# A change to a kernel

A Trainium2 kernel in raw Bass. Each change is traced through the code before it is run; then its result is given, and at the end why.

## The inputs

From the reference program:

~~~python
kernel_name = 'mk_seq_postln_d2_jaxref_r8_7576e4'
~~~

The reference program's inputs, by name, type and shape:

~~~text
L0_attn_x: float32 [2, 1024, 128]
L0_attn_W_K: float32 [16, 64, 128]
L0_attn_W_Q: float32 [16, 64, 128]
L0_attn_W_V: float32 [16, 64, 128]
L0_attn_W_O: float32 [128, 1024]
L0_ffn_W_r: float32 [128, 128]
L0_ffn_W_k: float32 [128, 128]
L0_ffn_W_v: float32 [128, 128]
L0_ffn_mu_r: float32 [128]
L0_ffn_mu_k: float32 [128]
L1_attn_bv_q: float32 [16, 8]
L1_attn_bv_k: float32 [16, 8]
L1_attn_bv_v: float32 [16, 8]
L1_ffn_Wr: float32 [128, 8]
L1_ffn_br: float32 [8]
L1_ffn_W1: float32 [8, 128, 128]
L1_ffn_b1: float32 [8, 128]
L1_ffn_W2: float32 [8, 128, 128]
L1_ffn_b2: float32 [8, 128]
~~~

## The kernel

This version passes the check below. Parts that the changes do not touch are left out, as marked.

~~~python
# ... lines 1 to 4 stand in the diff
ACT = mybir.ActivationFunctionType
AX = mybir.AxisListType
F32 = mybir.dt.float32
F32R = mybir.dt.float32r
BF16 = mybir.dt.bfloat16
P = 128
B = 2
T = 1024
NB = T // P
HALF = 512
PAIRS = 8
DH0 = 64
STEPS = B * PAIRS
# ... lines 18 to 28 left out
    at, users, free = {}, {}, 0
    before = {}
# ... lines 31 to 33 left out
        wide = 2 if isinstance(fill[1], tuple) and fill[1][0] >= 4 else 1
        at[fill] = [(free + n) % SLOTS for n in range(wide)]
        before[fill] = [(users[slot], n) for n, slot in enumerate(at[fill]) if slot in users]
# ... lines 37 to 47 left out
def softmax_attention(nc, psum, x_t, w_kq, w_v, tril, z_t, wo, w_o, w_o_loaded):
    with ExitStack() as ctx:
        def sb(name, shape, dt=F32):
            return ctx.enter_context(nc.sbuf_tensor("a0_" + name, shape, dt))
        def sem(name):
            return ctx.enter_context(nc.semaphore("a0_" + name))
# ... lines 54 to 63 left out
        V_SET = NB * 2 * P
# ... lines 65 to 88 left out
        exp_ready = sem("exp_ready")
# ... lines 90 to 152 left out
            def weigh(s, i):
                pe.wait_ge(v_scaled_ready, place(s, i) + 1)
                if PLACE[i] == 0 and s > 0:
                    pe.wait_ge(z_copied, s)
                w = (i + 1) * P
                for c0, c1 in ((0, min(w, HALF)), (HALF, w)):
                    if c1 <= c0:
                        continue
                    for h in range(2):
                        m = pe.matmul(z_acc[h * DH0:(h + 1) * DH0, c0:c1], v_scaled[i][:, h, :],
                                      e[h][i][:, c0:c1], start=(PLACE[i] == 0),
                                      stop=True, skip_group_check=True)
                m.then_inc(z_steps, 1)
# ... lines 166 to 223 left out
            def exponentials(s, i):
                for h in range(2):
                    act.wait_ge(min_ready, number(s, i, h) + 1)
                    nc.scalar.activation(e[h][i][:, :], e[h][i][:, :], ACT.Exp,
                                         bias=row_min[:, h, i:i + 1], scale=-1.0,
                                         accum_out=row_sum[:, h, i:i + 1]).then_inc(exp_ready, 1)
# ... lines 230 to 340 left out
GB = HALF // P
GROUPS = B * NB // GB
# ... lines 343 to 359 left out
def norm_root(nc, pool, norm, g, minus_half):
    shifted, square, inverse = norm["shifted"][g % 2], norm["square"][g % 2], norm["inverse"][g % 2]
    done, before = norm["root_steps"], g * ROOT_STEPS
    pool.wait_ge(norm["variance_ready"], (g + 1) * GB)
    nc.gpsimd.tensor_scalar(shifted[:, :], norm["moments"][g % 2][:, :, 1], EPS, None, ALU.add).then_inc(done, 1)
    pool.wait_ge(done, before + 1)
    nc.gpsimd.tensor_tensor(inverse[:, :], shifted[:, :], minus_half, ALU.pow).then_inc(done, 1)
    pool.wait_ge(done, before + 2)
    nc.gpsimd.tensor_tensor(square[:, :], inverse[:, :], inverse[:, :], ALU.mult).then_inc(done, 1)
    pool.wait_ge(done, before + 3)
    nc.gpsimd.tensor_tensor(square[:, :], square[:, :], shifted[:, :], ALU.mult).then_inc(done, 1)
    pool.wait_ge(done, before + 4)
    nc.gpsimd.tensor_scalar(square[:, :], square[:, :], -0.5, 1.5, ALU.mult, ALU.add).then_inc(done, 1)
    pool.wait_ge(done, before + 5)
    nc.gpsimd.tensor_tensor(inverse[:, :], inverse[:, :], square[:, :], ALU.mult).then_inc(norm["inverse_ready"], 1)
# ... lines 375 to 383 left out
QUAD = 4
QUADS = B * H1 // QUAD
PARTS = 4
# ... lines 387 to 393 left out
HIGH_HALF_FIRST = 2
RING1 = 6
BEHIND = 2
CHUNKS = [("q", 0), ("k", 0), ("q", 1), ("k", 1)]
STACK_AHEAD_AT = {5: ("q", 0), 6: ("k", 0), 8: ("q", 1)}
# ... lines 399 to 405 stand in the diff
        def sem(name):
            return ctx.enter_context(nc.semaphore("m_" + name))
        bank_a = [psum[:, g * HALF:(g + 1) * HALF] for g in range(GROUPS)]
# ... lines 409 to 411 left out
        def blocks(x):
            return x.rearrange("p (j d) -> p j d", j=GB)
        x2 = sb("x2", [P, B * NB, P])
        work = sb("work", [P, 8 * T])
# ... lines 416 to 420 left out
        mixed = [[in_work() for _ in range(2)] for _ in ("r", "k")]
        gate = [in_work() for _ in range(2)]
        y1 = [blocks(in_work()) for _ in range(2)]
# ... lines 424 to 429 stand in the diff
        w3 = sb("w3", [P, 3, P])
        cols = sb("cols", [P, 8])
# ... lines 432 to 434 left out
        xt_hi, xt_lo = sb("xt_hi", [P, B * T], F32R), sb("xt_lo", [P, B * T], F32R)
        q_stack = [sb(f"q{n}", [P, T], F32R) for n in range(2)]
        k_stack = [sb(f"k{n}", [P, T], F32R) for n in range(2)]
# ... lines 438 to 443 stand in the diff
        out_ready = sem("out_ready")
        x1_ready = sem("x1_ready")
# ... lines 446 to 473 left out
        attn_ready = sem("attn_ready")
# ... lines 475 to 480 stand in the diff
        ident, from_key_on = experts["consts"][:, P:2 * P], experts["consts"][:, 2 * P:3 * P]
        EXPERT_LOADS = len(experts["loads"])
        MU_R, MU_K, SQ, SK, OMR, OMK, SS = range(7)
        block = ctx.enter_context(nc.Block())
        def rows(g):
            return slice(g * GB, (g + 1) * GB)
# ... lines 487 to 498 left out
        def chunk_number(s, chunk):
            return s * len(CHUNKS) + CHUNKS.index(chunk)
        def chunk_bank(s, chunk):
            n = CHUNKS.index(chunk)
# ... lines 503 to 509 stand in the diff
                    eng.wait_ge(y3_ready, s)
            elif engine is nc.gpsimd:
# ... lines 512 to 520 stand in the diff
            engine.tensor_tensor(y3_part, out_rows, x2_part, ALU.add).then_inc(y3_ready, 1)
        @block.sync
        def _(sp):
            sp.dma_start(x1[:, :, :], x_rows).then_inc(x_loaded, 16)
            sp.dma_start(cols[:, 0:4], columns).then_inc(small_loaded, 16)
            sp.dma_start(choice[:, :, :, :, :], choices).then_inc(small_loaded, 16)
            sp.dma_start(sv[:, :], sign_v.partition_broadcast(P)).then_inc(small_loaded, 16)
            sp.dma_start(experts["consts"][:, :], experts["consts_dram"]).then_inc(small_loaded, 16)
            sp.dma_start(w3[:, :, :], w_rkv).then_inc(small_loaded, 16)
# ... lines 530 to 535 left out
        def _(pool):
# ... lines 537 to 551 left out
            norm_root(nc, pool, norm2, 3, minus_half)
            pool.wait_ge(last_part["setup_done"], 1)
            for s in range(QUADS - 1):
# ... lines 555 to 562 stand in the diff
            def project(g, half):
# ... lines 564 to 632 left out
            def scores(s, t):
# ... lines 634 to 641 left out
                for i, q0, width in CUTS[t]:
                    for j in range(QUAD):
                        r = slice(j * ROWS, (j + 1) * ROWS)
                        m = pe.matmul(slot_of(s, t, j // 2)[:, j % 2, col:col + width], k_stack[s % 2][r, i * P:(i + 1) * P],
                                      q_stack[s % 2][r, q0:q0 + width], start=True, stop=True)
# ... lines 647 to 653 stand in the diff
                    pe.wait_ge(stack_ready, (s + 1) * len(CHUNKS))
                if t == HIGH_HALF_FIRST:
                    pe.wait_ge(acc_read[1], s)
                n = tile_number(s, t)
                pe.wait_ge(attn_ready, 2 * n + 2)
                if t in DIAGONALS:
                    pe.wait_ge(masked_ready, masks_done(s, t))
                col = 0
                for i, q0, width in CUTS[t]:
                    for j in range(QUAD):
                        m = pe.matmul(acc[32 * j:32 * j + 32, q0:q0 + width], values[s % 2][:, i, j, :],
                                      a[n % RING1][:, j, col:col + width], start=((i, q0, width) in FIRST_TOUCH), stop=True, skip_group_check=True)
                    col += width
                m.then_inc(steps_done, 1)
            pe.wait_ge(choose_ready, 2)
            pe.wait_ge(split_ready, GROUPS)
            for chunk in CHUNKS:
                stack(0, chunk)
            for s in range(QUADS):
                for t in range(NT):
                    scores(s, t)
                    n = tile_number(s, t) - BEHIND
                    if n >= 0:
                        weigh(n // NT, n % NT)
                    if t in STACK_AHEAD_AT and s < QUADS - 1:
# ... lines 679 to 684 stand in the diff
        @block.scalar
        def _(act):
            def transposed1(g):
                act.wait_ge(x1t_psum, g + 1)
                b, t0 = g // 2, g % 2 * HALF
                nc.scalar.activation(x1t[:, b, 1 + t0:1 + t0 + HALF], bank_b[g], ACT.Copy).then_inc(x1t_ready, 1)
# ... lines 691 to 721 left out
            def attention(s, t, pair):
# ... lines 723 to 726 left out
                nc.scalar.activation(a[n % RING1][:, 2 * pair:2 * pair + 2, 0:width_of(t)], slot_of(s, t, pair), ACT.Sigmoid,
# ... lines 728 to 733 stand in the diff
        @block.vector
        def _(dve):
            def sign(out, x, tmp, n):
# ... lines 737 to 739 left out
                nc.vector.tensor_tensor(out, out, tmp, ALU.subtract).then_inc(signs_ready, 1)
# ... lines 741 to 827 left out
            def stacked(s, chunk):
                dve.wait_ge(stack_psum, chunk_number(s, chunk) + 1)
                what, half = chunk
                to = (q_stack if what == "q" else k_stack)[s % 2][:, half * HALF:half * HALF + HALF]
                nc.vector.tensor_copy(to, chunk_bank(s, chunk)).then_inc(stack_ready, 1)
            def turn(s, half):
                dve.wait_ge(steps_done, tile_number(s, NT - 1 if half else LOW_HALF_DONE) + 1)
                if half == 0 and s > 1:
                    dve.wait_ge(rows_ready, (s - 1) * MOVES)
                cut = slice(half * HALF, (half + 1) * HALF)
                nc.vector.transpose(squares[s % 2][:, cut], acc[:, cut]).then_inc(acc_read[half], 1)
            def statistics3(g):
                dve.wait_ge(y3_ready, (g // (GROUPS // B) + 1) * (QUADS // B))
# ... lines 841 to 849 stand in the diff
                dve.wait_ge(w1_high, 1)
                nc.vector.tensor_tensor(experts["w1_lo"][:, :], experts["w1"][:, :],
                                        experts["w1_hi"][:, :].bitcast(F32), ALU.subtract)
            dve.wait_ge(values_zeroed, 2)
            for chunk in CHUNKS:
# ... lines 855 to 887 stand in the diff
def expert_buffers(nc, ctx, z_t, consts, w_router, b_router, w1, b1, w2, b2):
    def sb(name, shape, dt=F32):
        return ctx.enter_context(nc.sbuf_tensor("e_" + name, shape, dt))
    x = {"consts": sb("consts", [P, 3 * P + E1]), "consts_dram": consts,
# ... lines 892 to 894 left out
         "w1_hi": sb("w1_hi", [P, E1 * P], F32R), "w1_lo": sb("w1_lo", [P, E1 * P], F32R)}
    x["loads"] = [(x["w_router"][:, 0:E1], w_router), (x["b_router"][:, :], b_router.partition_broadcast(P)),
# ... lines 897 to 903 stand in the diff
    def sem(name):
        return ctx.enter_context(nc.semaphore("e_" + name))
    bank = [psum[:, n * HALF:(n + 1) * HALF] for n in range(8)]
    hidden_bank = bank[0], bank[7]
# ... lines 908 to 916 stand in the diff
        return slice(g * GB, (g + 1) * GB)
    def two(name, shape, dt=F32):
        return [sb(f"{name}{n}", shape, dt) for n in range(2)]
    consts_f = experts["consts"]
    ident = consts_f[:, P:2 * P]
    wr, br, b1s, b2s, w2s = (experts[name] for name in ("w_router", "b_router", "b1", "b2", "w2"))
    w1_hi, w1_lo = experts["w1_hi"], experts["w1_lo"]
    upto = sb("upto", [P, P], BF16)
    ones = sb("ones", [P, P], BF16)
    free = iter(range(0, RING1 * 2 * T, HALF))
    def in_z_t(width=HALF):
        starts = [next(free) for _ in range(width // HALF)]
# ... lines 929 to 937 stand in the diff
    tied = two("tied", [P, GB, E1])
    top = two("top", [P, GB])
    gate = two("gate", [P, GB])
    chosen = [sb(f"chosen{g}", [P, GB, E1], BF16) for g in range(GROUPS)]
    earlier = two("earlier", [P, E1], BF16)
    group_sum = sb("group_sum", [P, E1])
    placed = two("placed", [P, GB, E1])
    weight = [sb(f"weight{n}", [P, PAD]) for n in range(GROUPS)]
    weight_t = two("weightt", [PAD, P])
# ... lines 947 to 949 left out
    setup_done = sem("setup_done")
    x3t_psum = sem("x3t_psum")
    x3t_ready = sem("x3t_ready")
    logits_t_psum = sem("logits_t_psum")
    logits_t_ready = sem("logits_t_ready")
    logits_psum = sem("logits_psum")
    routed = [sem(f"routed{g}") for g in range(GROUPS)]
    shifted_ready = sem("shifted_ready")
    exp_ready = sem("exp_ready")
    chosen_ready = sem("chosen_ready")
    group_summed = sem("group_summed")
    earlier_ready = sem("earlier_ready")
    places_psum = sem("places_psum")
    gx_ready = sem("gx_ready")
    gxt_psum = sem("gxt_psum")
    gxt_high = sem("gxt_high")
    gxt_ready = sem("gxt_ready")
    weight_ready = sem("weight_ready")
    weight_psum = sem("weight_psum")
    weight_t_ready = sem("weight_t_ready")
    bias_psum = sem("bias_psum")
    y_ready = sem("y_ready")
# ... lines 972 to 984 left out
    def gpsimd_program(pool):
# ... lines 986 to 988 left out
        nc.gpsimd.tensor_copy(upto[:, :], consts_f[:, 2 * P:3 * P]).then_inc(setup_done, 1)
    def gpsimd_roots(pool):
        for g in range(2, GROUPS):
# ... lines 992 to 1040 stand in the diff
                pe.wait_ge(gxt_high, g + 1)
            if step >= 2:
                pe.wait_ge(hid_ready, step - 1)
            at, w = hidden_bank[step % 2], slice(x * P, (x + 1) * P)
            pe.matmul(at, w1_hi[:, w], gxt_hi[g % 2][:, :], start=True, stop=False)
            pe.matmul(at, w1_lo[:, w], gxt_hi[g % 2][:, :], start=False, stop=False)
            if x == 0:
                pe.wait_ge(gxt_ready, g + 1)
            pe.matmul(at, w1_hi[:, w], gxt_lo[g % 2][:, :], start=False, stop=True).then_inc(hid_psum, 1)
        def output(step):
            pe.wait_ge(hid_ready, step + 1)
            if step >= 2:
                pe.wait_ge(expert_read, step - 1)
            for j in range(GB):
# ... lines 1055 to 1125 stand in the diff
            if step >= 2:
# ... lines 1127 to 1212 stand in the diff
        def combine(step):
            g, x = step // E1, step % E1
            if x == 0:
                dve.wait_ge(y_ready, g + 1)
                dve.wait_ge(weight_ready, g + 1)
# ... lines 1218 to 1225 left out
        def statistics4(g):
            dve.wait_ge(expert_read, (g + 1) * E1)
            if g >= 2:
                dve.wait_ge(final_ready, g - 1)
# ... lines 1230 to 1274 stand in the diff
        z_t = ctx.enter_context(nc.sbuf_tensor("z_t", [P, STEPS * T], F32))
        wo = ctx.enter_context(nc.sbuf_tensor("wo", [P, PAIRS, P], F32))
        w_o_loaded = ctx.enter_context(nc.semaphore("w_o_loaded"))
        softmax_attention(nc, psum, a["x_t"], a["w_kq"], a["w_v"], a["consts"][:, 0:P], z_t, wo, a["w_o"], w_o_loaded)
        y3 = z_t[:, RING1 * 2 * T:RING1 * 2 * T + B * T].rearrange("p (n d) -> p n d", d=P)
        experts = expert_buffers(nc, ctx, z_t, a["consts"], a["w_router"], a["b_router"], a["w1"], a["b1"], a["w2"], a["b2"])
        x3_ready = ctx.enter_context(nc.semaphore("x3_ready"))
        acc_read = [ctx.enter_context(nc.semaphore(f"acc_read{n}")) for n in range(2)]
# ... lines 1283 to 1291 stand in the diff
    from concourse.bass_utils import run_bass_kernel_spmd
    x = {name: np.asarray(value) for name, value in inputs.items()}
    def rows(y):
        return y.reshape(-1, P, y.shape[-1]).transpose(1, 0, 2)
    heads = np.stack([x["L0_attn_W_K"], x["L0_attn_W_Q"], x["L0_attn_W_V"]])
    e1 = x["L1_ffn_W1"].shape[0]
    choices = np.zeros((QUAD, QUAD, DH1, QUAD, 2, 2, QUAD, PARTS, DH1), np.float32)
# ... lines 1299 to 1304 left out
    choices = choices.reshape(P, QUAD, 2, 2, P)
# ... lines 1306 to 1333 left out
~~~

## The check

Each version is built for the chip and then run in the instruction-level simulator with its race detector on. The run must end, and the outputs must be finite and agree with the reference within bounds. A version can fail by a data race, a semaphore race, a deadlock, NaN or inf, wrong values, a read of memory that it has not written, or a refusal by the build. The simulator fills memory that was never written with NaN and refuses most reads of bytes that still belong to an earlier tile.

## Change 1, to the kernel above

~~~diff
--- before.py
+++ after.py
@@ -1,4 +1,5 @@
 from contextlib import ExitStack
+from functools import partial
 import concourse.bass as bass
 from concourse import mybir
 ALU = mybir.AluOpType
@@ -399,7 +400,7 @@
 STACK_OWN_AT = {0: ("k", 1)}
 STACKED_BEFORE = {0: 2, 2: 3, 3: 4}
 MOVES = QUAD * QUAD
-def mix_and_sigmoid_attention(nc, psum, x_rows, wo, w_o_loaded, w_rkv, columns, sign_v, choices, z_t, y3, acc_read, x3_ready, norm3, minus_half, experts, last_part):
+def mix_and_sigmoid_attention(nc, psum, x_rows, wo, w_o_loaded, w_rkv, columns, sign_v, choices, z_t, y3, acc_read, x3_ready, norm3, minus_half, experts, last_part_in):
     with ExitStack() as ctx:
         def sb(name, shape, dt=F32):
             return ctx.enter_context(nc.sbuf_tensor("m_" + name, shape, dt))
@@ -424,6 +425,7 @@
         y2 = [blocks(in_work()) for _ in range(2)]
         k_act = in_work()
         rest = in_work()
+        spare = work[:, 4 * T:7 * T]
         squares = [work[:, n * T:(n + 1) * T] for n in range(2)]
         out_rows = work[:, 2 * T:2 * T + NB * QUAD * DH1].rearrange("p (n j d) -> p n j d", n=NB, j=QUAD)
         a = [z_t[:, n * 2 * T:(n + 1) * 2 * T].rearrange("p (j q) -> p j q", j=QUAD) for n in range(RING1)]
@@ -438,6 +440,7 @@
         choice = sb("choice", [P, QUAD, 2, 2, P])
         choose = sb("choose", [P, QUAD, 2, 2, P], F32R)
         values = [sb(f"v{n}", [P, NB, QUAD, 32]) for n in range(2)]
+        last_part = last_part_in(spare, ctx)
         x_loaded = sem("x_loaded")
         small_loaded = sem("small_loaded")
         setup_done = sem("setup_done")
@@ -475,6 +478,7 @@
         steps_done = sem("steps_done")
         masked_ready = sem("masked_ready")
         rows_ready = sem("rows_ready")
+        last_rows_ready = sem("last_rows_ready")
         y3_ready = sem("y3_ready")
         norm1 = norm_buffers(sb, sem, "norm1")
         norm2 = norm_buffers(sb, sem, "norm2")
@@ -503,7 +507,8 @@
             return psum[:, (4 + n) * HALF:(5 + n) * HALF] if s == 0 else acc[:, 0:HALF]
         def move(eng, engine, s, n):
             j, c = n // QUAD, n % QUAD
-            if n == 0:
+            by_vector = engine is nc.vector
+            if n == 0 or by_vector and n == MOVES // 2:
                 eng.wait_ge(acc_read[0], s + 1)
                 eng.wait_ge(acc_read[1], s + 1)
                 if s > 0:
@@ -512,9 +517,13 @@
                 eng.wait_ge(rows_ready, s * MOVES + n)
             engine.tensor_copy(out_rows[32 * c:32 * c + 32, :, j, :],
                                squares[s % 2][32 * j:32 * j + 32, :].rearrange("p (n c d) -> p n c d", n=NB, c=QUAD)[:, :, c, 0:DH1]
-                               ).then_inc(rows_ready, 1)
+                               ).then_inc(last_rows_ready if by_vector else rows_ready, 1)
         def residual3(eng, engine, s):
-            eng.wait_ge(rows_ready, s * MOVES + MOVES)
+            if engine is nc.vector:
+                eng.wait_ge(last_rows_ready, MOVES // 2)
+                eng.wait_ge(rows_ready, s * MOVES + MOVES // 2)
+            else:
+                eng.wait_ge(rows_ready, s * MOVES + MOVES)
             b, h0 = s // (QUADS // B), s % (QUADS // B) * (QUAD * DH1)
             x2_part, y3_part = (x[:, bass.ds(b * NB, NB), bass.ds(h0, QUAD * DH1)].rearrange("p n (j d) -> p n j d", j=QUAD)
                                 for x in (x2, y3))
@@ -555,8 +564,12 @@
                 for n in range(MOVES):
                     move(pool, nc.gpsimd, s, n)
                 residual3(pool, nc.gpsimd, s)
-            norm_root(nc, pool, norm3, 0, minus_half)
-            norm_root(nc, pool, norm3, 1, minus_half)
+                if s == 3:
+                    norm_root(nc, pool, norm3, 0, minus_half)
+                if s == 4:
+                    norm_root(nc, pool, norm3, 1, minus_half)
+            for n in range(MOVES // 2):
+                move(pool, nc.gpsimd, QUADS - 1, n)
             last_part["roots"](pool)
         @block.tensor
         def _(pe):
@@ -647,7 +660,39 @@
                         if j % 2 and (i, q0, width) == CUTS[t][-1]:
                             m.then_inc(scores_ready, 1)
                     col += width
+            def route(s, t):
+                if (s, t) in ((5, 2), (6, 2), (7, 2)):
+                    pe.wait_ge(acc_read[1], s)
+                if (s, t) == (5, 2):
+                    last_part["turn_x3"](pe, 0)
+                if (s, t) == (5, 3):
+                    last_part["router"](pe, 0)
+                if (s, t) == (6, 2):
+                    last_part["turn_logits"](pe, 0)
+                if (s, t) == (6, 3):
+                    pe.wait_ge(last_part["routed"][0], 1)
+                    last_part["turn_x3"](pe, 1)
+                if (s, t) == (7, 2):
+                    last_part["router"](pe, 1)
+                if (s, t) == (7, 3):
+                    pe.wait_ge(last_part["logits_t_ready"], 2)
+                    last_part["places"](pe, 0)
+                if (s, t) == (7, 5):
+                    pe.wait_ge(acc_read[0], QUADS)
+                    last_part["turn_gx"](pe, 0)
+                if (s, t) == (7, 6):
+                    pe.wait_ge(last_part["gxt_ready"], 1)
+                    last_part["turn_logits"](pe, 1)
+                if (s, t) == (7, 7):
+                    pe.wait_ge(last_part["routed"][1], 1)
+                    last_part["turn_weight"](pe, 0)
             def weigh(s, t):
+                if t == HIGH_HALF_FIRST and s == 5:
+                    pe.wait_ge(last_part["logits_t_ready"], 1)
+                if t == HIGH_HALF_FIRST and s == 6:
+                    pe.wait_ge(last_part["x3t_ready"], 2)
+                if t == HIGH_HALF_FIRST and s == 7:
+                    pe.wait_ge(last_part["routed"][0], 11)
                 if t == 0:
                     pe.wait_ge(values_ready, s + 1)
                     pe.wait_ge(acc_read[0], s)
@@ -679,6 +724,7 @@
                         stack(s + 1, STACK_AHEAD_AT[t])
                     if t in STACK_OWN_AT and s > 0:
                         stack(s, STACK_OWN_AT[t])
+                    route(s, t)
             for t in range(NT - BEHIND, NT):
                 weigh(QUADS - 1, t)
             last_part["tensor"](pe)
@@ -728,6 +774,10 @@
                                      scale=4.0 * DH1 ** -0.5).then_inc(attn_ready, 1)
             for s in range(QUADS):
                 for t in range(NT):
+                    if (s, t) == (6, 6):
+                        last_part["exponentials"](act, 0)
+                    if (s, t) == (7, 8):
+                        last_part["exponentials"](act, 1)
                     for pair in range(2):
                         attention(s, t, pair)
             last_part["scalar"](act)
@@ -841,9 +891,6 @@
                 norm_statistics(nc, dve, norm3, g, y3[:, rows(g), :])
             def apply3(g):
                 norm_apply(nc, dve, norm3, g, y3[:, rows(g), :], y3[:, rows(g), :], x3_ready)
-            def next_stacked(s, chunk):
-                if s < QUADS - 1:
-                    stacked(s + 1, chunk)
             def split_experts():
                 dve.wait_ge(experts_loaded, 16 * EXPERT_LOADS)
                 nc.vector.tensor_copy(experts["w1_hi"][:, :], experts["w1"][:, :]).then_inc(w1_high, 1)
@@ -855,33 +902,65 @@
                 stacked(0, chunk)
             prepare(0, 0)
             for s in range(QUADS):
+                if s == 5:
+                    apply3(0)
+                if s == 6:
+                    apply3(1)
                 if s > 0:
                     stacked(s, ("k", 1))
                 mask(s, 0)
                 if s > 0:
                     turn(s - 1, 1)
                 mask(s, 1)
+                if s == 5:
+                    last_part["copied_x3"](dve, 0)
+                if s == 6:
+                    last_part["choose_logits"](dve, 0)
+                if s == 7:
+                    last_part["copied_logits"](dve, 1)
                 mask(s, 2)
+                if s == 5:
+                    last_part["copied_logits"](dve, 0)
+                if s == 6:
+                    last_part["copied_x3"](dve, 1)
+                if s == 7:
+                    last_part["weigh"](dve, 0)
                 mask(s, 3)
                 turn(s, 0)
-                next_stacked(s, ("q", 0))
+                if s == 2:
+                    split_experts()
+                if s == 6:
+                    last_part["choose_expert"](dve, 0)
                 if s < QUADS - 1:
+                    stacked(s + 1, ("q", 0))
                     prepare(s + 1, (s + 1) % 2)
-                else:
+                    stacked(s + 1, ("k", 0))
+                if s == 4:
                     statistics3(0)
-                    split_experts()
+                if s == 5:
                     statistics3(1)
-                next_stacked(s, ("k", 0))
+                if s == 6:
+                    last_part["scale"](dve, 0)
+                if s == 7:
+                    last_part["accumulate"](dve, 0)
+                    last_part["high_part"](dve, 0)
+                    last_part["low_part"](dve, 0)
+                    last_part["choose_logits"](dve, 1)
+                    last_part["choose_expert"](dve, 1)
+                    last_part["copied_weight"](dve, 0)
                 mask(s, 7)
-                next_stacked(s, ("q", 1))
+                if s < QUADS - 1:
+                    stacked(s + 1, ("q", 1))
                 mask(s, 8)
-            apply3(0)
-            apply3(1)
+            last_part["scale"](dve, 1)
             turn(QUADS - 1, 1)
-            for n in range(MOVES):
-                move(dve, nc.vector, QUADS - 1, n)
-            residual3(dve, nc.vector, QUADS - 1)
-            last_part["vector"](dve)
+            def last_moves():
+                for n in range(MOVES // 2, MOVES):
+                    move(dve, nc.vector, QUADS - 1, n)
+            def last_residual():
+                residual3(dve, nc.vector, QUADS - 1)
+                dve.wait_ge(y3_ready, QUADS)
+            last_part["vector"](dve, last_moves, last_residual)
 E1 = 8
 CAPACITY = B * T // E1
 PAD = 96
@@ -897,7 +976,7 @@
                   (x["w1"][:, :], w1.rearrange("p e u -> p (e u)")), (x["w2"][:, :, :], w2), (x["b1"][:, :], b1)]
     x["loads"] += [(x["b2"][j * E1:(j + 1) * E1, j * P:(j + 1) * P], b2) for j in range(GB)]
     return x
-def mixture_of_experts(nc, ctx, psum, experts, z_t, y3, acc_read, x3_ready, norm3, minus_half, out):
+def mixture_of_experts(nc, psum, experts, z_t, y3, acc_read, x3_ready, norm3, minus_half, out, spare, ctx):
     N = B * NB
     def sb(name, shape, dt=F32):
         return ctx.enter_context(nc.sbuf_tensor("e_" + name, shape, dt))
@@ -908,9 +987,13 @@
     output_bank = bank[2:4]
     turned_bank = bank[4:6]
     small_bank = bank[6], bank[1]
-    logits_bank = [x[:, 0:P].rearrange("p (j e) -> p j e", j=GB)[:, :, 0:E1] for x in small_bank]
-    places_bank = [x[:, 0:GB * E1].rearrange("p (j e) -> p j e", j=GB) for x in small_bank]
-    weight_bank = [x[0:PAD, 0:P] for x in small_bank]
+    low, high = bank[6], bank[7]
+    x3_bank = [high, high, turned_bank[0], turned_bank[1]]
+    gx_bank = [low, turned_bank[1], turned_bank[0], turned_bank[1]]
+    router_bank = [high, high, small_bank[0], small_bank[1]]
+    logits_bank = [high, low, small_bank[0], small_bank[1]]
+    places_bank = [x[:, 0:GB * E1].rearrange("p (j e) -> p j e", j=GB) for x in (high, small_bank[1], small_bank[0], small_bank[1])]
+    weight_bank = [x[0:PAD, 0:P] for x in (low, small_bank[1], small_bank[0], small_bank[1])]
     def blocks(x):
         return x.rearrange("p (j d) -> p j d", j=GB)
     def rows(g):
@@ -929,9 +1012,9 @@
         return z_t[:, starts[0]:starts[0] + width]
     gxt_hi, gxt_lo = two("gxt_hi", [P, HALF], F32R), two("gxt_lo", [P, HALF], F32R)
     x3 = y3
-    x3t = [in_z_t() for _ in range(2)]
-    logits_t = [in_z_t()[:, 0:P] for _ in range(2)]
-    gx = [blocks(in_z_t()) for _ in range(2)]
+    x3t = [spare[:, n * HALF:(n + 1) * HALF] for n in range(2)]
+    gx = [blocks(spare[:, n * HALF:(n + 1) * HALF]) for n in range(2, 4)]
+    logits_t = [spare[:, 4 * HALF + n * P:4 * HALF + (n + 1) * P] for n in range(2)]
     logits = two("logits", [P, GB, E1])
     ex = two("ex", [P, GB, E1])
     rest = two("rest", [P, GB, E1])
@@ -992,49 +1075,49 @@
             norm_root(nc, pool, norm3, g, minus_half)
         for g in range(GROUPS):
             norm_root(nc, pool, norm4, g, minus_half)
+    def turn_x3(pe, g):
+        pe.wait_ge(x3_ready, g + 1)
+        if g >= 2:
+            pe.wait_ge(y_ready, g - 1)
+        for j in range(GB):
+            m = pe.transpose(x3_bank[g][:, j * P:(j + 1) * P], x3[:, g * GB + j, :], ident)
+        m.then_inc(x3t_psum, 1)
+    def router(pe, g):
+        pe.wait_ge(x3t_ready, g + 1)
+        if g >= 2:
+            pe.wait_ge(weight_t_ready, g - 1)
+        for j in range(GB):
+            m = pe.matmul(router_bank[g][32 * j:32 * j + 32, 0:P], wr[:, :], x3t[g % 2][:, j * P:(j + 1) * P],
+                          start=True, stop=True)
+        m.then_inc(logits_t_psum, 1)
+    def turn_logits(pe, g):
+        pe.wait_ge(logits_t_ready, g + 1)
+        pe.transpose(logits_bank[g][:, 0:P], logits_t[g % 2][:, :], ident).then_inc(logits_psum, 1)
+    def places(pe, g):
+        pe.wait_ge(chosen_ready, g + 1)
+        at = places_bank[g]
+        m = pe.matmul(at, upto[:, :], chosen[g][:, :, :], start=True, stop=True)
+        for back in range(1, GB):
+            m = pe.matmul(at[:, back:GB, :], ones[:, :], chosen[g][:, 0:GB - back, :], start=False, stop=True,
+                          skip_group_check=True)
+        if g >= 1:
+            pe.wait_ge(earlier_ready, g)
+            m = pe.matmul(at, ones[:, :], earlier[g % 2][:, :].unsqueeze(1).broadcast_to([P, GB, E1]), start=False, stop=True,
+                          skip_group_check=True)
+        m.then_inc(places_psum, 1)
+    def turn_gx(pe, g):
+        pe.wait_ge(gx_ready, g + 1)
+        for j in range(GB):
+            m = pe.transpose(gx_bank[g][:, j * P:(j + 1) * P], gx[g % 2][:, j, :], ident)
+        m.then_inc(gxt_psum, 1)
+    def turn_weight(pe, g):
+        pe.wait_ge(weight_ready, g + 1)
+        pe.transpose(weight_bank[g], weight[g][:, :], ident).then_inc(weight_psum, 1)
+    def bias(pe, g):
+        pe.wait_ge(weight_t_ready, g + 1)
+        pe.wait_ge(gxt_ready, g + 1)
+        pe.matmul(turned_bank[g % 2], weight_t[g % 2][:, :], b2s[:, :], start=True, stop=True).then_inc(bias_psum, 1)
     def tensor_program(pe):
-        def turn_x3(g):
-            pe.wait_ge(x3_ready, g + 1)
-            if g >= 2:
-                pe.wait_ge(y_ready, g - 1)
-            for j in range(GB):
-                m = pe.transpose(turned_bank[g % 2][:, j * P:(j + 1) * P], x3[:, g * GB + j, :], ident)
-            m.then_inc(x3t_psum, 1)
-        def router(g):
-            pe.wait_ge(x3t_ready, g + 1)
-            if g >= 2:
-                pe.wait_ge(weight_t_ready, g - 1)
-            for j in range(GB):
-                m = pe.matmul(small_bank[g % 2][32 * j:32 * j + 32, 0:P], wr[:, :], x3t[g % 2][:, j * P:(j + 1) * P],
-                              start=True, stop=True)
-            m.then_inc(logits_t_psum, 1)
-        def turn_logits(g):
-            pe.wait_ge(logits_t_ready, g + 1)
-            pe.transpose(small_bank[g % 2][:, 0:P], logits_t[g % 2][:, :], ident).then_inc(logits_psum, 1)
-        def places(g):
-            pe.wait_ge(chosen_ready, g + 1)
-            at = places_bank[g % 2]
-            m = pe.matmul(at, upto[:, :], chosen[g][:, :, :], start=True, stop=True)
-            for back in range(1, GB):
-                m = pe.matmul(at[:, back:GB, :], ones[:, :], chosen[g][:, 0:GB - back, :], start=False, stop=True,
-                              skip_group_check=True)
-            if g >= 1:
-                pe.wait_ge(earlier_ready, g)
-                m = pe.matmul(at, ones[:, :], earlier[g % 2][:, :].unsqueeze(1).broadcast_to([P, GB, E1]), start=False, stop=True,
-                              skip_group_check=True)
-            m.then_inc(places_psum, 1)
-        def turn_gx(g):
-            pe.wait_ge(gx_ready, g + 1)
-            for j in range(GB):
-                m = pe.transpose(turned_bank[g % 2][:, j * P:(j + 1) * P], gx[g % 2][:, j, :], ident)
-            m.then_inc(gxt_psum, 1)
-        def turn_weight(g):
-            pe.wait_ge(weight_ready, g + 1)
-            pe.transpose(weight_bank[g % 2], weight[g][:, :], ident).then_inc(weight_psum, 1)
-        def bias(g):
-            pe.wait_ge(weight_t_ready, g + 1)
-            pe.wait_ge(gxt_ready, g + 1)
-            pe.matmul(turned_bank[g % 2], weight_t[g % 2][:, :], b2s[:, :], start=True, stop=True).then_inc(bias_psum, 1)
         def hidden(step):
             g, x = step // E1, step % E1
             if x == 0:
@@ -1055,71 +1138,50 @@
                 m = pe.matmul(output_bank[step % 2][:, j * P:(j + 1) * P], hid[step % 2][:, j * P:(j + 1) * P],
                               w2s[:, step % E1, :], start=True, stop=True)
             m.then_inc(expert_psum, 1)
-        turn_x3(0)
-        turn_x3(1)
-        pe.wait_ge(acc_read[0], QUADS)
-        router(0)
-        router(1)
-        turn_logits(0)
-        turn_logits(1)
-        pe.wait_ge(setup_done, 1)
-        places(0)
-        turn_gx(0)
+        hidden(0)
+        bias(pe, 0)
         pe.wait_ge(acc_read[1], QUADS)
-        hidden(0)
-        turn_weight(0)
-        bias(0)
         for step in range(GROUPS * E1):
             g, x = step // E1, step % E1
             if step + 1 < GROUPS * E1:
                 hidden(step + 1)
             output(step)
-            if x == 0 and g + 1 < GROUPS:
-                places(g + 1)
-                turn_gx(g + 1)
+            if x == 2 and g + 1 < GROUPS:
+                places(pe, g + 1)
+                turn_gx(pe, g + 1)
             if x == 5 and g + 1 < GROUPS:
-                turn_weight(g + 1)
+                turn_weight(pe, g + 1)
             if x == 7 and g + 1 < GROUPS:
-                bias(g + 1)
-            for n, at in ((2, 2), (3, 9)):
+                bias(pe, g + 1)
+            for n, at in ((2, 4), (3, 9)):
                 if step == at:
-                    turn_x3(n)
+                    turn_x3(pe, n)
                 if step == at + 1:
-                    router(n)
+                    router(pe, n)
                 if step == at + 2:
-                    turn_logits(n)
+                    turn_logits(pe, n)
+    def exponentials(act, g):
+        act.wait_ge(shifted_ready, g + 1)
+        nc.scalar.activation(ex[g % 2][:, :, :], ex[g % 2][:, :, :], ACT.Sigmoid).then_inc(exp_ready, 1)
     def scalar_program(act):
         def turned_x3(g):
             act.wait_ge(x3t_psum, g + 1)
-            if g >= 2:
-                act.wait_ge(logits_psum, g - 1)
-            nc.scalar.activation(x3t[g % 2][:, :], turned_bank[g % 2], ACT.Copy).then_inc(x3t_ready, 1)
-        def exponentials(g):
-            act.wait_ge(shifted_ready, g + 1)
-            nc.scalar.activation(ex[g % 2][:, :, :], ex[g % 2][:, :, :], ACT.Sigmoid).then_inc(exp_ready, 1)
+            act.wait_ge(logits_psum, g - 1)
+            nc.scalar.activation(x3t[g % 2][:, :], x3_bank[g], ACT.Copy).then_inc(x3t_ready, 1)
         def high_part(g):
             act.wait_ge(gxt_psum, g + 1)
             if g >= 2:
                 act.wait_ge(hid_psum, (g - 1) * E1)
-            nc.scalar.activation(gxt_hi[g % 2][:, :], turned_bank[g % 2], ACT.Copy).then_inc(gxt_high, 1)
+            nc.scalar.activation(gxt_hi[g % 2][:, :], gx_bank[g], ACT.Copy).then_inc(gxt_high, 1)
         def turned_weight(g):
             act.wait_ge(weight_psum, g + 1)
             if g >= 2:
                 act.wait_ge(bias_psum, g - 1)
-            nc.scalar.activation(weight_t[g % 2][:, :], weight_bank[g % 2], ACT.Copy).then_inc(weight_t_ready, 1)
+            nc.scalar.activation(weight_t[g % 2][:, :], weight_bank[g], ACT.Copy).then_inc(weight_t_ready, 1)
         def copied_logits(g):
             act.wait_ge(logits_t_psum, g + 1)
-            if g >= 2:
-                act.wait_ge(logits_psum, g - 1)
-            nc.scalar.activation(logits_t[g % 2][:, :], small_bank[g % 2][:, 0:P], ACT.Copy).then_inc(logits_t_ready, 1)
-        turned_x3(0)
-        turned_x3(1)
-        copied_logits(0)
-        copied_logits(1)
-        exponentials(0)
-        high_part(0)
-        exponentials(1)
-        turned_weight(0)
+            act.wait_ge(logits_psum, g - 1)
+            nc.scalar.activation(logits_t[g % 2][:, :], router_bank[g][:, 0:P], ACT.Copy).then_inc(logits_t_ready, 1)
         for step in range(GROUPS * E1):
             g, x = step // E1, step % E1
             act.wait_ge(hid_psum, step + 1)
@@ -1127,86 +1189,100 @@
                 act.wait_ge(expert_psum, step - 1)
             nc.scalar.activation(hid[step % 2][:, :], hidden_bank[step % 2], ACT.Relu,
                                  bias=b1s[:, x:x + 1]).then_inc(hid_ready, 1)
-            if x == 1 and g + 1 < GROUPS:
+            if x == 3 and g + 1 < GROUPS:
                 high_part(g + 1)
             if x == 5 and g + 1 < GROUPS:
                 turned_weight(g + 1)
-            for n, at in ((2, 2), (3, 9)):
+            for n, at in ((2, 4), (3, 9)):
                 if step == at + 1:
                     turned_x3(n)
                 if step == at + 2:
                     copied_logits(n)
                 if step == at + 4:
-                    exponentials(n)
-    def vector_program(dve):
-        def wide(x):
-            return x[:, :].unsqueeze(2).broadcast_to([P, GB, E1])
+                    exponentials(act, n)
+    def wide(x):
+        return x[:, :].unsqueeze(2).broadcast_to([P, GB, E1])
+    def copied_x3(dve, g):
+        dve.wait_ge(x3t_psum, g + 1)
+        nc.vector.tensor_copy(x3t[g % 2][:, :], x3_bank[g]).then_inc(x3t_ready, 1)
+    def copied_logits(dve, g):
+        dve.wait_ge(logits_t_psum, g + 1)
+        nc.vector.tensor_copy(logits_t[g % 2][:, :], router_bank[g][:, 0:P]).then_inc(logits_t_ready, 1)
+    def high_part(dve, g):
+        dve.wait_ge(gxt_psum, g + 1)
+        nc.vector.tensor_copy(gxt_hi[g % 2][:, :], gx_bank[g]).then_inc(gxt_high, 1)
+    def copied_weight(dve, g):
+        dve.wait_ge(weight_psum, g + 1)
+        nc.vector.tensor_copy(weight_t[g % 2][:, :], weight_bank[g]).then_inc(weight_t_ready, 1)
+    def choose_logits(dve, g):
+        p = g % 2
+        dve.wait_ge(logits_psum, g + 1)
+        nc.vector.tensor_tensor(logits[p][:, :, :], logits_bank[g][:, 0:P].rearrange("p (j e) -> p j e", j=GB)[:, :, 0:E1],
+                                br[:, :].unsqueeze(1).broadcast_to([P, GB, E1]), ALU.add).then_inc(routed[g], 1)
+    def choose_expert(dve, g):
+        p = g % 2
+        dve.wait_ge(routed[g], 1)
+        nc.vector.tensor_reduce(top[p][:, :], logits[p][:, :, :], AX.X, ALU.max).then_inc(routed[g], 1)
+        dve.wait_ge(routed[g], 2)
+        nc.vector.tensor_tensor(ex[p][:, :, :], logits[p][:, :, :], wide(top[p]), ALU.subtract).then_inc(shifted_ready, 1)
+        nc.vector.tensor_tensor(tied[p][:, :, :], logits[p][:, :, :], wide(top[p]), ALU.is_equal).then_inc(routed[g], 1)
+        dve.wait_ge(routed[g], 3)
+        nc.vector.tensor_tensor(tied[p][:, :, :], tied[p][:, :, :],
+                                consts_f[:, 3 * P:3 * P + E1].unsqueeze(1).broadcast_to([P, GB, E1]), ALU.mult).then_inc(routed[g], 1)
+        dve.wait_ge(routed[g], 4)
+        nc.vector.tensor_reduce(top[p][:, :], tied[p][:, :, :], AX.X, ALU.max).then_inc(routed[g], 1)
+        dve.wait_ge(routed[g], 5)
+        nc.vector.tensor_tensor(chosen[g][:, :, :], tied[p][:, :, :], wide(top[p]), ALU.is_equal).then_inc(chosen_ready, 1)
+    def scale(dve, g):
+        p = g % 2
+        dve.wait_ge(exp_ready, g + 1)
+        nc.vector.tensor_scalar(rest[p][:, :, :], ex[p][:, :, :], -1.0, 1.0, ALU.mult, ALU.add).then_inc(routed[g], 1)
+        dve.wait_ge(routed[g], 6)
+        nc.vector.reciprocal(rest[p][:, :, :], rest[p][:, :, :]).then_inc(routed[g], 1)
+        dve.wait_ge(routed[g], 7)
+        nc.vector.tensor_tensor(ex[p][:, :, :], ex[p][:, :, :], rest[p][:, :, :], ALU.mult).then_inc(routed[g], 1)
+        dve.wait_ge(routed[g], 8)
+        nc.vector.tensor_reduce(gate[p][:, :], ex[p][:, :, :], AX.X, ALU.add).then_inc(routed[g], 1)
+        dve.wait_ge(routed[g], 9)
+        nc.vector.reciprocal(gate[p][:, :], gate[p][:, :]).then_inc(routed[g], 1)
+        dve.wait_ge(routed[g], 10)
+        if g >= 2:
+            dve.wait_ge(gxt_psum, g - 1)
+        nc.vector.tensor_tensor(gx[p][:, :, :], x3[:, rows(g), :], gate[p][:, :].unsqueeze(2).broadcast_to([P, GB, P]),
+                                ALU.mult).then_inc(gx_ready, 1)
+    def accumulate(dve, g):
+        after = earlier[(g + 1) % 2]
+        dve.wait_ge(chosen_ready, g + 1)
+        if g >= 1:
+            dve.wait_ge(places_psum, g)
+        nc.vector.tensor_reduce(group_sum[:, :], chosen[g][:, :, :].rearrange("p j e -> p e j"), AX.X,
+                                ALU.add).then_inc(group_summed, 1)
+        dve.wait_ge(group_summed, g + 1)
+        if g == 0:
+            nc.vector.tensor_copy(after[:, :], group_sum[:, :]).then_inc(earlier_ready, 1)
+        else:
+            nc.vector.tensor_tensor(after[:, :], earlier[g % 2][:, :], group_sum[:, :], ALU.add).then_inc(earlier_ready, 1)
+    def weigh(dve, g):
+        p = g % 2
+        dve.wait_ge(places_psum, g + 1)
+        nc.vector.tensor_scalar(placed[p][:, :, :], places_bank[g], float(CAPACITY), None,
+                                ALU.is_lt).then_inc(routed[g], 1)
+        dve.wait_ge(routed[g], 11)
+        nc.vector.tensor_tensor(placed[p][:, :, :], placed[p][:, :, :], chosen[g][:, :, :], ALU.mult).then_inc(routed[g], 1)
+        dve.wait_ge(routed[g], 12)
+        nc.vector.tensor_tensor(weight[g][:, 0:GB * E1].rearrange("p (j e) -> p j e", j=GB), placed[p][:, :, :],
+                                wide(gate[p]), ALU.mult).then_inc(weight_ready, 1)
+    def low_part(dve, g):
+        dve.wait_ge(gxt_high, g + 1)
+        nc.vector.tensor_tensor(gxt_lo[g % 2][:, :], gx_bank[g], gxt_hi[g % 2][:, :].bitcast(F32),
+                                ALU.subtract).then_inc(gxt_ready, 1)
+    def vector_program(dve, last_moves, last_residual):
         def statistics3(g):
             if g >= 2:
                 dve.wait_ge(x3_ready, g - 1)
             norm_statistics(nc, dve, norm3, g, y3[:, rows(g), :])
         def apply3(g):
             norm_apply(nc, dve, norm3, g, y3[:, rows(g), :], x3[:, rows(g), :], x3_ready)
-        def choose(g):
-            p = g % 2
-            dve.wait_ge(logits_psum, g + 1)
-            nc.vector.tensor_tensor(logits[p][:, :, :], logits_bank[g % 2],
-                                    br[:, :].unsqueeze(1).broadcast_to([P, GB, E1]), ALU.add).then_inc(routed[g], 1)
-            dve.wait_ge(routed[g], 1)
-            nc.vector.tensor_reduce(top[p][:, :], logits[p][:, :, :], AX.X, ALU.max).then_inc(routed[g], 1)
-            dve.wait_ge(routed[g], 2)
-            nc.vector.tensor_tensor(ex[p][:, :, :], logits[p][:, :, :], wide(top[p]), ALU.subtract).then_inc(shifted_ready, 1)
-            nc.vector.tensor_tensor(tied[p][:, :, :], logits[p][:, :, :], wide(top[p]), ALU.is_equal).then_inc(routed[g], 1)
-            dve.wait_ge(routed[g], 3)
-            nc.vector.tensor_tensor(tied[p][:, :, :], tied[p][:, :, :],
-                                    consts_f[:, 3 * P:3 * P + E1].unsqueeze(1).broadcast_to([P, GB, E1]), ALU.mult).then_inc(routed[g], 1)
-            dve.wait_ge(routed[g], 4)
-            nc.vector.tensor_reduce(top[p][:, :], tied[p][:, :, :], AX.X, ALU.max).then_inc(routed[g], 1)
-            dve.wait_ge(routed[g], 5)
-            nc.vector.tensor_tensor(chosen[g][:, :, :], tied[p][:, :, :], wide(top[p]), ALU.is_equal).then_inc(chosen_ready, 1)
-        def scale(g):
-            p = g % 2
-            dve.wait_ge(exp_ready, g + 1)
-            nc.vector.tensor_scalar(rest[p][:, :, :], ex[p][:, :, :], -1.0, 1.0, ALU.mult, ALU.add).then_inc(routed[g], 1)
-            dve.wait_ge(routed[g], 6)
-            nc.vector.reciprocal(rest[p][:, :, :], rest[p][:, :, :]).then_inc(routed[g], 1)
-            dve.wait_ge(routed[g], 7)
-            nc.vector.tensor_tensor(ex[p][:, :, :], ex[p][:, :, :], rest[p][:, :, :], ALU.mult).then_inc(routed[g], 1)
-            dve.wait_ge(routed[g], 8)
-            nc.vector.tensor_reduce(gate[p][:, :], ex[p][:, :, :], AX.X, ALU.add).then_inc(routed[g], 1)
-            dve.wait_ge(routed[g], 9)
-            nc.vector.reciprocal(gate[p][:, :], gate[p][:, :]).then_inc(routed[g], 1)
-            dve.wait_ge(routed[g], 10)
-            if g >= 2:
-                dve.wait_ge(gxt_psum, g - 1)
-            nc.vector.tensor_tensor(gx[p][:, :, :], x3[:, rows(g), :], gate[p][:, :].unsqueeze(2).broadcast_to([P, GB, P]),
-                                    ALU.mult).then_inc(gx_ready, 1)
-        def accumulate(g):
-            after = earlier[(g + 1) % 2]
-            dve.wait_ge(chosen_ready, g + 1)
-            if g >= 1:
-                dve.wait_ge(places_psum, g)
-            nc.vector.tensor_reduce(group_sum[:, :], chosen[g][:, :, :].rearrange("p j e -> p e j"), AX.X,
-                                    ALU.add).then_inc(group_summed, 1)
-            dve.wait_ge(group_summed, g + 1)
-            if g == 0:
-                nc.vector.tensor_copy(after[:, :], group_sum[:, :]).then_inc(earlier_ready, 1)
-            else:
-                nc.vector.tensor_tensor(after[:, :], earlier[g % 2][:, :], group_sum[:, :], ALU.add).then_inc(earlier_ready, 1)
-        def weigh(g):
-            p = g % 2
-            dve.wait_ge(places_psum, g + 1)
-            nc.vector.tensor_scalar(placed[p][:, :, :], places_bank[g % 2], float(CAPACITY), None,
-                                    ALU.is_lt).then_inc(routed[g], 1)
-            dve.wait_ge(routed[g], 11)
-            nc.vector.tensor_tensor(placed[p][:, :, :], placed[p][:, :, :], chosen[g][:, :, :], ALU.mult).then_inc(routed[g], 1)
-            dve.wait_ge(routed[g], 12)
-            nc.vector.tensor_tensor(weight[g][:, 0:GB * E1].rearrange("p (j e) -> p j e", j=GB), placed[p][:, :, :],
-                                    wide(gate[p]), ALU.mult).then_inc(weight_ready, 1)
-        def low_part(g):
-            dve.wait_ge(gxt_high, g + 1)
-            nc.vector.tensor_tensor(gxt_lo[g % 2][:, :], turned_bank[g % 2], gxt_hi[g % 2][:, :].bitcast(F32),
-                                    ALU.subtract).then_inc(gxt_ready, 1)
         def begin(g):
             dve.wait_ge(bias_psum, g + 1)
             nc.vector.tensor_tensor(y[:, rows(g), :], blocks(turned_bank[g % 2]), x3[:, rows(g), :], ALU.add).then_inc(y_ready, 1)
@@ -1230,45 +1306,47 @@
             norm_statistics(nc, dve, norm4, g, y[:, rows(g), :])
         def apply4(g):
             norm_apply(nc, dve, norm4, g, y[:, rows(g), :], final[:, rows(g), :], final_ready)
-        dve.wait_ge(setup_done, 1)
-        choose(0)
-        scale(0)
-        choose(1)
-        low_part(0)
-        accumulate(0)
-        weigh(0)
-        scale(1)
-        accumulate(1)
-        statistics3(2)
-        statistics3(3)
         begin(0)
-        apply3(2)
+        last_moves()
+        accumulate(dve, 1)
         for step in range(GROUPS * E1):
             g, x = step // E1, step % E1
             combine(step)
             if step == 1:
+                last_residual()
+                statistics3(2)
+            if step == 2:
+                statistics3(3)
+            if step == 3:
+                apply3(2)
+            if step == 4:
                 apply3(3)
-            if x == 2 and g + 1 < GROUPS:
-                low_part(g + 1)
-            if x == 3 and g + 1 < GROUPS:
-                weigh(g + 1)
+            if x == 4 and g + 1 < GROUPS:
+                low_part(dve, g + 1)
+                weigh(dve, g + 1)
             if x == 1 and g >= 1:
                 statistics4(g - 1)
             if x == 7 and g >= 1:
                 apply4(g - 1)
             if x == 7 and g + 1 < GROUPS:
                 begin(g + 1)
-            for n, at in ((2, 2), (3, 9)):
+            for n, at in ((2, 4), (3, 9)):
                 if step == at + 3:
-                    choose(n)
+                    choose_logits(dve, n)
+                    choose_expert(dve, n)
                 if step == at + 4:
-                    scale(n)
+                    scale(dve, n)
                     if n + 1 < GROUPS:
-                        accumulate(n)
+                        accumulate(dve, n)
         statistics4(GROUPS - 1)
         apply4(GROUPS - 1)
     return {"sync": sync_program, "gpsimd": gpsimd_program, "tensor": tensor_program, "scalar": scalar_program,
-            "vector": vector_program, "setup_done": setup_done, "roots": gpsimd_roots}
+            "vector": vector_program, "setup_done": setup_done, "roots": gpsimd_roots,
+            "turn_x3": turn_x3, "router": router, "turn_logits": turn_logits, "places": places, "turn_gx": turn_gx,
+            "turn_weight": turn_weight, "exponentials": exponentials, "copied_x3": copied_x3, "copied_logits": copied_logits,
+            "choose_logits": choose_logits, "choose_expert": choose_expert, "scale": scale, "accumulate": accumulate,
+            "weigh": weigh, "high_part": high_part, "low_part": low_part, "copied_weight": copied_weight,
+            "routed": routed, "x3t_ready": x3t_ready, "logits_t_ready": logits_t_ready, "gxt_ready": gxt_ready}
 def build(nc, a, out):
     with ExitStack() as ctx:
         psum = ctx.enter_context(nc.psum_tensor("psum", [P, 8 * HALF], F32))
@@ -1283,9 +1361,9 @@
         norm3 = norm_buffers(lambda name, shape: ctx.enter_context(nc.sbuf_tensor(name, shape, F32)),
                              lambda name: ctx.enter_context(nc.semaphore(name)), "norm3")
         minus_half = ctx.enter_context(nc.sbuf_tensor("minus_half", [P, GB], F32))
-        last_part = mixture_of_experts(nc, ctx, psum, experts, z_t, y3, acc_read, x3_ready, norm3, minus_half[:, :], out)
+        last_part_in = partial(mixture_of_experts, nc, psum, experts, z_t, y3, acc_read, x3_ready, norm3, minus_half[:, :], out)
         mix_and_sigmoid_attention(nc, psum, a["x_rows"], wo, w_o_loaded, a["w_rkv"], a["columns"], a["sign_v"], a["choices"], z_t,
-                                  y3, acc_read, x3_ready, norm3, minus_half[:, :], experts, last_part)
+                                  y3, acc_read, x3_ready, norm3, minus_half[:, :], experts, last_part_in)
 def kernel(**inputs):
     import numpy as np
     import concourse.bacc as bacc
~~~

### Trace

**Step 1. The diff, hunk by hunk.**
- `partial` is imported. `last_part_in(spare, ctx)` builds the expert part inside the mixing context, with `spare = work[:, 4T:7T]`.
- New semaphore `last_rows_ready`. `move` and `residual3` split the last quad between Pool (n 0..7) and Vector (n 8..15).
- Pool runs `norm_root(norm3, 0/1)` after s=3 and s=4.
- PE gains `route` and three waits in `weigh`.
- ACT runs `exponentials(0)` before tile (6,6) and `exponentials(1)` before (7,8).
- Vector interleaves `apply3`, `statistics3`, `split_experts` and the group 0/1 routing into s=2..7.
- Per-group bank tables use `low` (bank 6) and `high` (bank 7). `x3t`, `gx` and `logits_t` move to `spare`.
- `tensor_program`, `scalar_program` and `vector_program` lose their prologues and change step numbers. The PE and Vector waits on `setup_done` go.

**Step 2. Arguments and storage.** The partial binds `nc` through `out`, then receives `spare, ctx`, matching the new signature. `spare` holds 3072 columns: `x3t` at 0..1023, `gx` at 1024..2047, `logits_t` at 2048..2303. `squares` takes work 0..2T and `out_rows` 2T..2T+256, so neither overlaps. Older tenants of `spare` are mixing-phase buffers; their allocation order is partly left out. The expert tiles keep their sizes, so no SBUF growth needs summing.

**Step 3. Early norm, can it deadlock?** `QUADS` is 8. Pool finishes s=3 (`y3_ready` 4) and waits for `variance_ready` 4. Vector supplies it in s=4 with `statistics3(0)`, which needs `y3_ready` 4. Before it, `turn(4,0)` needs `rows_ready` 48, already met by s 0..2. In s=5 `turn(5,0)` needs 64, met by s 0..3; `statistics3(1)` then frees root 1. Pool's s=4 moves need `turn(4,1)`, which follows `apply3(0)`; root 0 precedes those moves. No cycle.

**Step 4. Removed `setup_done` waits.** Pool itself keeps `pool.wait_ge(last_part["setup_done"], 1)` ahead of its moves. Vector's `turn(2,0)` waits for `rows_ready` 16, and PE later waits for `acc_read`. `upto` and the earlier setup are thus ordered by a chain. Loaded router weights are covered too: `split_experts` at s=2 waits for every load, and `x3t_ready` follows from Vector.

**Step 5. `high` during s=5.** PE order is scores(5,2), weigh(5,0), route(5,2). The route waits `acc_read[1]` 5, then `x3_ready` 1. Vector reads with `copied_x3(0)` after mask(5,1). Route(5,3) waits `x3t_ready` 1 before `router` overwrites bank 7. Vector's `copied_logits(0)` comes before mask(5,3). Does weigh(5,2) overwrite it early? It waits `logits_t_ready` 1. Tiles 0 and 1 cannot reach this half, by `HIGH_HALF_FIRST = 2`.

**Step 6. s=6.** Route(6,2) waits `acc_read[1]` 6 and writes logits 0 to bank 7; `choose_logits(0)` makes `routed[0]` 1. Route(6,3) waits for that, then turns x3 group 1. Weigh(6,2) waits `x3t_ready` 2, supplied before mask(6,3).
ACT stops before (6,6) for `shifted_ready` 1. Vector first needs turn(6,0), whose PE tile 2 is weighed at t=4. The scores there use slots freed by ACT tiles through 3, if the three two-bank slots are as the banks suggest; `slot_of` is left out. `rows_ready` 80 needs Pool s≤4 only. `scale(0)` then receives `exp_ready` 1.

**Step 7. s=7 with counts.** Group 0: logits 1, top 2, tied 3, product 4, tie top 5; `scale` takes it to 10; the `placed` operation gives 11. PE writes places to bank 7 at (7,3) after `logits_t_ready` 2, and weigh(7,2) waits `routed[0]` 11. That is exactly the instruction that reads the bank.
Bank 6: route(7,5) waits `acc_read[0]` 8 before gx; (7,6) waits `gxt_ready` 1 after both reads; (7,7) waits `routed[1]` 1 before weight. No stack-ahead exists at s=7. Vector produces `shifted_ready` 2 before asking for weight, so ACT's stop at (7,8) does not trap PE at (7,7). Each waiter is served by an earlier instruction of its supplier.

**Step 8. Last moves.** Pool starts n=0 and Vector n=8 only after both `acc_read` values are 8 and `y3_ready` is 7. They write different j of `out_rows` (0,1 against 2,3). Pool raises `rows_ready` to 7*16+8=120 and Vector raises the other counter to 8; `residual3` waits for both. Splitting the counter prevents mixed increments. `dve.wait_ge(y3_ready, QUADS)` closes the residual write before `statistics3(2)`.

**Step 9. Entry to experts.** Does `hidden(0)` overwrite an unread score in bank 0? The final weigh has `pe.wait_ge(attn_ready, 2 * n + 2)` for the last tile, so all ACT reads are complete. Bias writes bank 4 under the same protection. `hidden(1)` in bank 7 follows `acc_read[1]` 8. Reused `a` storage receives `hid` and `y` only after `hid_psum` or `bias_psum`; the Trainium skill's TensorE page states MATMULs complete in program order, so the weigh reads precede these.

**Step 10. Expert loop.**
- Step 2: places(1) uses bank 1 and gx(1) bank 5. ACT reads at 3, Vector at 4.
- Step 4: x3(2) enters bank 4 after `y_ready` 1 and `apply3(2)` at step 3. Router(2) at 5 enters bank 6 after `weight_t_ready` 1.
- Step 5: weight(1) enters bank 1 after Vector's weigh(1).
- Step 9: x3(3) enters bank 5 after `y_ready` 2. Places(2) at 10 follows choice at 7 and accumulation at 8.
- Steps 18 and 21: places(3), then weight(3), use bank 1 after choice at 12 and weigh at 20.

`earlier[1]` is read by places(1) before accumulate(2) rewrites it, by `places_psum` 2.

**Step 11. Mixed incrementers.** `x3t_ready`, `logits_t_ready`, `gxt_high` and `weight_t_ready` get Vector increments, then ACT ones. Each ACT increment awaits a PE result issued after PE waited for the Vector value. For example `weight_psum` 2 follows bias(0), which waited `weight_t_ready` 1. No wait can be met by a different early increment.

**Step 12. Weighing.** No failing line was found. The riskiest new access is temporary use of accumulator bank 7; `pe.wait_ge(last_part["routed"][0], 11)` closes its last use, alongside the s=5 and s=6 waits. Remaining doubt lies in omitted tenants of `spare` and the tile cuts. The forecast is a pass.

Verdict before the run: it passes the check (chance of passing: 82 in 100).

### Result

The version passed the check. It also gave the right result on a Trainium2 chip.

## Why change 1 passed

A near version failed with a data race:

~~~text
RaceCondition: Single-core race (core 0)
READ(z_t) without proper synchronization with prior op WRITE(z_t) which is DVE instruction #1003, but this READ is only synchronized with DVE instructions through #998.
Prior Instruction I-8076 : DVE TensorTensor wait:S[m_rows_ready]>=120 out=[dt.float32@z_t_set+13408:[[16384, 128], [128, 8], [1, 32]]] in=[dt.float32@m_work_set+2048:[[8192, 128], [1, 256]], dt.float32@m_x2_set+1120:[[2048, 128], [128, 8], [1, 32]]] op=AluOpType.add  update:S[m_y3_ready]++1
[cut]
~~~

From that version to this one:

~~~diff
--- before.py
+++ after.py
@@ -960,4 +960,5 @@
             def last_residual():
                 residual3(dve, nc.vector, QUADS - 1)
+                dve.wait_ge(y3_ready, QUADS)
             last_part["vector"](dve, last_moves, last_residual)
 E1 = 8
~~~

The tightest spot is the `last_residual()` / `statistics3(2)` pair at step 1. `residual3(dve, nc.vector, QUADS - 1)` writes the last y3 columns on the Vector engine, and the next Vector work reads rows of groups 2 and 3. `dve.wait_ge(y3_ready, QUADS)` closes it: 7 increments from Pool plus this one make 8.

The near version lacks only that wait. Its message names the writer by its operands: z_t column 13408 = 12288 + 1024 + 96, the second batch's rows at `h0` 96 of quad 7, with `m_work` 2048 (`out_rows`) as input and the wait `m_rows_ready` at 120 = 7*16 + 8. The reader's text is cut. It is likely the first statistics read, ordered with DVE only through #998. Inside `statistics3(2)` the only printed wait, `x3_ready` 1, was met long before.

The message shows the missing order, and the rule is in the Trainium skill's VectorE page: the pipeline DRAIN does not make a same-engine read-after-write safe.

The old kernel needed no such line. Between the residual and its `statistics3(2)` stood `choose(0)` and others, whose waits on `routed[0]` are met by later Vector instructions.

The trace in hindsight. Step 8 decided it: it names the added wait as what "closes the residual write before `statistics3(2)`", which is the line the near version lacks. Step 12 instead ranks bank 7 as riskiest; that access is closed by `routed[0]` 11, as stated.

Step 10 is false in "Places(2) at 10 follows choice at 7 and accumulation at 8": `places(pe, 2)` waits for `chosen_ready` 3 and `earlier_ready` 2, which `accumulate(dve, 1)` gives before the loop; the accumulation at step 8 raises it to 3, for places(3).

Steps 5 and 6 rest on the omitted `CUTS`, `LOW_HALF_DONE` and `slot_of`, and step 2 on the omitted tenants of `spare`. The pass settles these doubts for the simulator, and the chip run gave right values.

To carry over. When work between a Vector write and a later Vector read of the same bytes is moved away, check for a semaphore wait that covers that write, since issue order on the engine does not make the read safe.
